# A change to a kernel

A Trainium2 kernel in Tile for eight cores. Each change is traced through the code before it is run; then its result is given, and at the end why.

## The inputs

From the reference program:

~~~python
kernel_name = 'mk_adj_resnorm_d2_adj_r2_01cb90'
~~~

The reference program's inputs, by name, type and shape, before any split over the cores:

~~~text
x: bfloat16 [128, 128, 128]
adj: bfloat16 [128, 128]
L0_gnn_W1: bfloat16 [256, 128]
L0_gnn_b1: bfloat16 [256]
L0_gnn_g1: bfloat16 [256]
L0_gnn_be1: bfloat16 [256]
L0_gnn_W2: bfloat16 [128, 256]
L0_gnn_b2: bfloat16 [128]
L0_gnn_g2: bfloat16 [128]
L0_gnn_be2: bfloat16 [128]
L1_gnn_Wg0: bfloat16 [128, 128]
L1_gnn_bg0: bfloat16 [128]
L1_gnn_Wg1: bfloat16 [128, 128]
L1_gnn_bg1: bfloat16 [128]
L1_gnn_Wih: bfloat16 [4, 512, 128]
L1_gnn_Whh: bfloat16 [4, 512, 128]
L1_gnn_bih: bfloat16 [4, 512]
L1_gnn_bhh: bfloat16 [4, 512]
~~~

## The kernel

This version passes the check below.

~~~python
from concourse import mybir
from concourse.masks import make_identity
BF = mybir.dt.bfloat16
F32 = mybir.dt.float32
ACT = mybir.ActivationFunctionType
ALU = mybir.AluOpType
AX = mybir.AxisListType
GROUPS = [list(range(8))]
EPS = 1e-5
NB = 16
NG = 4
GB = NB // NG
ROWS = 16384.0
GATE = {"i": (0, 0), "o": (1, 3), "f": (2, 1), "g": (3, 2)}
LAG = 7
def input_shard_spec():
    return {"x": (("core_a", "core_b", "hbm"), None, None)}
def kernel(tc, ins, outs):
    nc = tc.nc
    out = outs[0]
    pe, dve, act, pool = nc.tensor, nc.vector, nc.scalar, nc.gpsimd
    def mm(o, l, r, start, stop=True):
        pe.matmul(o, l, r, start=start, stop=stop, skip_group_check=True)
    with (
        tc.sbuf_pool(name="const", bufs=1) as cp,
        tc.sbuf_pool(name="work", bufs=3) as wp,
        tc.psum_pool(name="psg", bufs=3) as psg,
        tc.psum_pool(name="pss", bufs=2) as pss,
    ):
        def big():
            return psg.tile([128, 1024], F32, name="g")
        def small(shape=None, dt=F32):
            return pss.tile(shape or [128, 512], dt, name="s")
        act.preload_act_table_set("sigmoid_and_others")
        adjn = cp.tile([128, 128], BF, name="adjn")
        nc.sync.dma_start(out=adjn[:], in_=ins["adj"][:, :])
        x = cp.tile([128, NB, 128], BF, name="x")
        for i in range(4):
            eng = nc.scalar if i % 2 == 0 else nc.sync
            eng.dma_start(out=x[:, 4 * i:4 * i + 4, :], in_=ins["x"][4 * i:4 * i + 4].rearrange("b n d -> n b d"))
        w1n = cp.tile([128, 2, 128], BF, name="w1n")
        nc.scalar.dma_start(out=w1n[:], in_=ins["L0_gnn_W1"].rearrange("(c p) d -> p c d", p=128))
        w2n = cp.tile([128, 256], BF, name="w2n")
        nc.sync.dma_start(out=w2n[:], in_=ins["L0_gnn_W2"][:, :])
        wihn = cp.tile([128, 4, 4, 128], BF, name="wihn")
        nc.sync.dma_start(out=wihn[:], in_=ins["L1_gnn_Wih"].rearrange("s (p r) h -> p s r h", r=4))
        idf = cp.tile([128, 128], F32, name="idf")
        make_identity(nc, idf[:])
        idx = cp.tile([128, 129], BF, name="idx")
        dve.memset(idx[:, 128:129], 1.0)
        dve.tensor_copy(idx[:, 0:128], idf[:])
        idb = idx[:, 0:128]
        noti = cp.tile([128, 128], F32, name="noti")
        dve.tensor_scalar(noti[:], idf[:], -1.0, 1.0, op0=ALU.mult, op1=ALU.add)
        mhalf = cp.tile([128, 16], F32, name="mhalf")
        dve.memset(mhalf[:], -0.5)
        onec = cp.tile([128, 1], F32, name="onec")
        dve.memset(onec[:], 1.0)
        yr = cp.tile([128, NB, 132], BF, name="yr")
        dve.memset(yr[:, :, 128:129], 1.0)
        vec = cp.tile([6, 128], BF, name="vec")
        nc.gpsimd.dma_start(out=vec[0:2, :], in_=ins["L0_gnn_g1"].rearrange("(c p) -> c p", p=128))
        nc.gpsimd.dma_start(out=vec[2:4, :], in_=ins["L0_gnn_be1"].rearrange("(c p) -> c p", p=128))
        nc.gpsimd.dma_start(out=vec[4:5, :], in_=ins["L0_gnn_g2"].rearrange("(c p) -> c p", p=128))
        nc.gpsimd.dma_start(out=vec[5:6, :], in_=ins["L0_gnn_be2"].rearrange("(c p) -> c p", p=128))
        ap = small([128, 129])
        mm(ap[:], adjn[:], idx[:], True)
        junk = cp.tile([128, 128], F32, name="junk")
        dg = cp.tile([128, 2], F32, name="dg")
        dve.scalar_tensor_tensor(junk[:], adjn[:], 1.0, noti[:], ALU.mult, ALU.mult, accum_out=dg[:, 0:1])
        dve.scalar_tensor_tensor(dg[:, 1:2], ap[:, 128:129], 1.0, dg[:, 0:1], ALU.add, ALU.add)
        dinv = cp.tile([128, 1], F32, name="dinv")
        pool.tensor_tensor(dinv[:], dg[:, 1:2], mhalf[:, 0:1], ALU.pow)
        ant = cp.tile([128, 128], F32, name="ant")
        dve.tensor_tensor(ant[:], ap[:, 0:128], idf[:], ALU.add)
        adjT = cp.tile([128, 128], BF, name="adjT")
        dve.tensor_copy(adjT[:], ap[:, 0:128])
        bT = cp.tile([128, 128], BF, name="bT")
        dve.tensor_scalar(bT[:], ant[:], dinv[:], None, op0=ALU.mult)
        for i in range(2):
            ps = big()
            for j in range(2):
                k = 2 * i + j
                mm(ps[:, 512 * j:512 * j + 512], bT[:], x[:, 4 * k:4 * k + 4, :], True)
                o = yr[:, 4 * k:4 * k + 4, 0:128]
                src = ps[:, 512 * j:512 * j + 512].rearrange("p (b d) -> p b d", d=128)
                if j == 0:
                    act.activation(o, src, ACT.Copy, scale=dinv[:, 0:1])
                else:
                    dve.tensor_scalar(o, src, dinv[:], None, op0=ALU.mult)
        gp = small([128, 129])
        for b in range(NB):
            mm(gp[:], yr[:, b, 0:128], yr[:, b, 0:129], b == 0, b == NB - 1)
        ps = small([128, 256], BF)
        for c in range(2):
            pe.transpose(ps[:, 128 * c:128 * c + 128], w1n[:, c, :], idb)
        w1f = cp.tile([128, 256], F32, name="w1f")
        act.copy(w1f[:], ps[:])
        w1t = cp.tile([128, 256], BF, name="w1t")
        act.copy(w1t[:], ps[:])
        gs = cp.tile([128, 129], F32, name="gs")
        dve.tensor_copy(gs[:], gp[:])
        tp = small([128, 260])
        mm(tp[:, 0:256], gs[:, 0:128], w1f[:], True)
        sp = big()
        for c in range(2):
            mm(sp[:, c:c + 1], w1f[:, 128 * c:128 * c + 128], gs[:, 128:129], c == 0)
        pr = cp.tile([128, 256], F32, name="pr")
        dve.tensor_tensor(pr[:], tp[:, 0:256], w1f[:], ALU.mult)
        for c in range(2):
            mm(sp[:, 2 + c:3 + c], pr[:, 128 * c:128 * c + 128], onec[:], False)
        st1 = cp.tile([128, 4], F32, name="st1")
        dve.tensor_scalar(st1[:], sp[:, 0:4], 1.0 / ROWS, None, op0=ALU.mult)
        ev1 = cp.tile([128, 8, 4], F32, name="ev1")
        ev2 = cp.tile([128, 8, 2], F32, name="ev2")
        ev3 = [cp.tile([128, 8, 512], BF, name="ev3_%d" % g) for g in range(NG)]
        with tc.collective(replica_groups=GROUPS, shared_outs=[ev1[:], ev2[:]] + [e[:] for e in ev3], sems=2 + NG) as cc:
            def bcast(dst, src, k):
                inc = cc.remote_dma_broadcast_einops(dst[:], src[:], remote_sem=cc.sems[k], repeat="R p f -> S p R f")
                cc.wait_inc(cc.sems[k], inc, acquire=[dst[:]])
            bcast(ev1, st1, 0)
            cen = cp.tile([128, 128], BF, name="cen")
            dve.tensor_scalar(cen[:], idf[:], 1.0 / 128, None, op0=ALU.subtract)
            dmat = cp.tile([128, 128], F32, name="dmat")
            dve.tensor_scalar(dmat[:], idf[:], dinv[:], None, op0=ALU.mult)
            an = cp.tile([128, 128], F32, name="an")
            dve.tensor_tensor(an[:], adjn[:], idf[:], ALU.add)
            ps = small([128, 128])
            mm(ps[:], an[:], dmat[:], True)
            ahT = cp.tile([128, 128], BF, name="ahT")
            dve.tensor_scalar(ahT[:], ps[:], dinv[:], None, op0=ALU.mult)
            yT = cp.tile([128, NB, 128], BF, name="yT")
            for i in range(4):
                ps = small()
                for b in range(4):
                    mm(ps[:, 128 * b:128 * b + 128], x[:, 4 * i + b, :], ahT[:], True)
                (act.copy if i % 2 else dve.tensor_copy)(
                    yT[:, 4 * i:4 * i + 4, :], ps[:].rearrange("p (b n) -> p b n", n=128))
            ps = small([128, 6], BF)
            pe.transpose(ps[:], vec[:], idb[0:6, 0:6])
            vc = cp.tile([128, 6], F32, name="vc")
            act.copy(vc[:], ps[:])
            def bn_coeffs(ev, n, gam, bet, nm):
                s = cp.tile([128, 2 * n], F32, name=nm + "s")
                dve.tensor_reduce(s[:], ev[:].rearrange("p r f -> p f r"), AX.X, ALU.add)
                m2 = cp.tile([128, n], F32, name=nm + "m2")
                dve.tensor_tensor(m2[:], s[:, 0:n], s[:, 0:n], ALU.mult)
                var = cp.tile([128, n], F32, name=nm + "v")
                dve.scalar_tensor_tensor(var[:], s[:, n:2 * n], EPS, m2[:], ALU.add, ALU.subtract)
                rstd = cp.tile([128, n], F32, name=nm + "r")
                pool.tensor_tensor(rstd[:], var[:], mhalf[:, 0:n], ALU.pow)
                sc = cp.tile([128, n], F32, name=nm + "sc")
                dve.tensor_tensor(sc[:], rstd[:], gam, ALU.mult)
                ms = cp.tile([128, n], F32, name=nm + "ms")
                dve.tensor_tensor(ms[:], s[:, 0:n], sc[:], ALU.mult)
                sh = cp.tile([128, n], F32, name=nm + "sh")
                dve.tensor_tensor(sh[:], bet, ms[:], ALU.subtract)
                return sc, sh
            s1, t1 = bn_coeffs(ev1, 2, vc[:, 0:2], vc[:, 2:4], "b1")
            ps = small([128, 256], BF)
            for c in range(2):
                pe.transpose(ps[:, 128 * c:128 * c + 128], w2n[:, 128 * c:128 * c + 128], idb)
            w2t = cp.tile([128, 2, 128], BF, name="w2t")
            act.copy(w2t[:], ps[:].rearrange("p (c o) -> p c o", c=2))
            hT = cp.tile([128, 2, 2048], BF, name="hT")
            bst = cp.tile([128, 4, 6], F32, name="bst")
            yTf = yT[:].rearrange("p b n -> p (b n)")
            for k in range(4):
                ps = big()
                for c in range(2):
                    mm(ps[:, 512 * c:512 * c + 512], w1t[:, 128 * c:128 * c + 128], yTf[:, 512 * k:512 * k + 512], True)
                act.activation(hT[:, 0, 512 * k:512 * k + 512], ps[:, 0:512], ACT.Relu, bias=t1[:, 0:1], scale=s1[:, 0:1])
                if k % 2 == 0:
                    act.activation(hT[:, 1, 512 * k:512 * k + 512], ps[:, 512:1024], ACT.Relu, bias=t1[:, 1:2], scale=s1[:, 1:2])
                else:
                    tmp = wp.tile([128, 512], BF, name="rl")
                    dve.tensor_scalar(tmp[:], ps[:, 512:1024], s1[:, 1:2], t1[:, 1:2], op0=ALU.mult, op1=ALU.add)
                    dve.tensor_scalar(hT[:, 1, 512 * k:512 * k + 512], tmp[:], 0.0, None, op0=ALU.max)
                po = small()
                for c in range(2):
                    mm(po[:], w2t[:, c, :], hT[:, c, 512 * k:512 * k + 512], c == 0, c == 1)
                dve.bn_stats(bst[:, k, :], po[:])
            mv = cp.tile([128, 2], F32, name="mv")
            dve.bn_aggr(mv[:], bst[:].rearrange("p k s -> p (k s)"))
            st2 = cp.tile([128, 2], F32, name="st2")
            mm2 = cp.tile([128, 1], F32, name="mm2")
            dve.scalar_tensor_tensor(mm2[:], mv[:, 0:1], mv[:, 0:1], mv[:, 1:2], ALU.mult, ALU.add)
            dve.tensor_scalar(st2[:, 0:1], mv[:, 0:1], 0.125, None, op0=ALU.mult)
            dve.tensor_scalar(st2[:, 1:2], mm2[:], 0.125, None, op0=ALU.mult)
            bcast(ev2, st2, 1)
            wg = cp.tile([128, 2, 128], BF, name="wg")
            nc.sync.dma_start(out=wg[:, 0, :], in_=ins["L1_gnn_Wg0"][:, :])
            nc.scalar.dma_start(out=wg[:, 1, :], in_=ins["L1_gnn_Wg1"][:, :])
            whhn = cp.tile([128, 3, 4, 128], BF, name="whhn")
            nc.sync.dma_start(out=whhn[:], in_=ins["L1_gnn_Whh"][1:4].rearrange("s (p r) h -> p s r h", r=4))
            bias2 = cp.tile([128, 16, 128], BF, name="bias2")
            pool.memset(bias2[:], 0.0)
            nc.gpsimd.dma_start(out=bias2[0:1], in_=ins["L1_gnn_bih"].rearrange("s (g p) -> (s g) p", p=128).unsqueeze(0))
            nc.gpsimd.dma_start(out=bias2[1:2], in_=ins["L1_gnn_bhh"].rearrange("s (g p) -> (s g) p", p=128).unsqueeze(0))
            bgb = cp.tile([128, 2, 256], BF, name="bgb")
            pool.memset(bgb[:], 0.0)
            nc.gpsimd.dma_start(out=bgb[:, 0, 128:256], in_=ins["L1_gnn_bg0"].rearrange("(o p) -> o p", o=1).to_broadcast([128, 128]))
            nc.gpsimd.dma_start(out=bgb[:, 1, 128:256], in_=ins["L1_gnn_bg1"].rearrange("(o p) -> o p", o=1).to_broadcast([128, 128]))
            ones = cp.tile([128, 512], BF, name="ones")
            pool.memset(ones[:], 1.0)
            xT = cp.tile([128, NB, 128], BF, name="xT")
            for i in range(2):
                ps = small([128, 1024], BF)
                for b in range(8):
                    pe.transpose(ps[:, 128 * b:128 * b + 128], x[:, 8 * i + b, :], idb)
                (act.copy if i else dve.tensor_copy)(
                    xT[:, 8 * i:8 * i + 8, :], ps[:].rearrange("p (b n) -> p b n", n=128))
            ccw = cp.tile([128, 256], BF, name="ccw")
            dve.tensor_copy(ccw[:, 0:128], cen[:])
            ps = small([128, 128])
            mm(ps[:], cen[:], wg[:, 0, :], True)
            dve.tensor_copy(ccw[:, 128:256], ps[:])
            wihT = cp.tile([128, 4, 512], BF, name="wihT")
            whhT = cp.tile([128, 4, 512], BF, name="whhT")
            for dst, src, s, so in [(wihT, wihn, k, 0) for k in range(4)] + [(whhT, whhn, k, 1) for k in range(1, 4)]:
                ps = small([128, 512], BF)
                for r in range(4):
                    pe.transpose(ps[:, 128 * r:128 * r + 128], src[:, s - so, r, :], idb)
                act.copy(dst[:, s, :].rearrange("h (p r) -> h r p", r=4), ps[:].rearrange("h (r p) -> h r p", r=4))
            s2, t2 = bn_coeffs(ev2, 1, vc[:, 4:5], vc[:, 5:6], "b2")
            w2s = cp.tile([128, 256], BF, name="w2s")
            dve.tensor_scalar(w2s[:], w2n[:], s2[:], None, op0=ALU.mult)
            ps = small()
            for c in range(2):
                mm(ps[:, 256 * c:256 * c + 256], w2s[:, 128 * c:128 * c + 128], ccw[:], True)
            xt2 = cp.tile([128, NB, 128], BF, name="xt2")
            dve.tensor_scalar(xt2[:], xT[:], t2[:], None, op0=ALU.add)
            mz = cp.tile([128, 2, 256], BF, name="mz")
            act.copy(mz[:, 0, :], ps[:, 0:256])
            dve.tensor_copy(mz[:, 1, :], ps[:, 256:512])
            def step(hc, p, j, bs, state):
                nb = len(bs)
                nw = 128 // p
                n = nb * nw
                win = hc[:, bs[0]:bs[0] + nb, 0:nw * p].rearrange("h b (k j) -> h b k j", j=p)
                ps = big()
                per = 256 if n > 128 else 128
                gt = ps[:, 0:4 * per].rearrange("h (s n) -> h s n", s=4)
                names = ["i", "o", "g"] if j == 0 else ["i", "o", "f", "g"]
                seen = set()
                for nm in names:
                    slot, blk = GATE[nm]
                    o = gt[:, slot, 0:n]
                    bank = slot * per // 512
                    w = slice(128 * blk, 128 * blk + 128)
                    mm(o.rearrange("h (b k) -> h b k", b=nb), wihT[:, p - 1, w], win[:, :, :, j], bank not in seen, False)
                    seen.add(bank)
                    mm(o, bias2[:, 4 * (p - 1) + blk, :], ones[:, 0:n], False, j == 0)
                if j:
                    for nm in names:
                        slot, blk = GATE[nm]
                        mm(gt[:, slot, 0:n], whhT[:, p - 1, 128 * blk:128 * blk + 128], state["h"][:, 0:n], False, True)
                ga = wp.tile([128, 4, 256], BF, name="ga", bufs=6)
                ns = 2 if j == 0 else 3
                act.activation(ga[:, 0:ns, 0:n], gt[:, 0:ns, 0:n], ACT.Sigmoid)
                act.activation(ga[:, 3, 0:n], gt[:, 3, 0:n], ACT.Tanh)
                yield
                c = wp.tile([128, 256], BF, name="c", bufs=10)
                if j == 0:
                    dve.tensor_tensor(c[:, 0:n], ga[:, 0, 0:n], ga[:, 3, 0:n], ALU.mult)
                else:
                    fc = wp.tile([128, 256], BF, name="fc", bufs=6)
                    dve.tensor_tensor(fc[:, 0:n], ga[:, 2, 0:n], state["c"][:, 0:n], ALU.mult)
                    ig = wp.tile([128, 256], BF, name="ig", bufs=6)
                    dve.tensor_tensor(ig[:, 0:n], ga[:, 0, 0:n], ga[:, 3, 0:n], ALU.mult)
                    dve.tensor_tensor(c[:, 0:n], ig[:, 0:n], fc[:, 0:n], ALU.add)
                th = wp.tile([128, 256], BF, name="th", bufs=6)
                act.activation(th[:, 0:n], c[:, 0:n], ACT.Tanh)
                if j == p - 1:
                    dve.tensor_tensor(win[:, :, :, j], ga[:, 1, 0:n].rearrange("h (b k) -> h b k", b=nb),
                                      th[:, 0:n].rearrange("h (b k) -> h b k", b=nb), ALU.mult)
                else:
                    h = wp.tile([128, 256], BF, name="h", bufs=10)
                    dve.tensor_tensor(h[:, 0:n], ga[:, 1, 0:n], th[:, 0:n], ALU.mult)
                    state["h"] = h
                state["c"] = c
                yield
            def group(g):
                zv = [big() for _ in range(2)]
                ss = wp.tile([128, 4], F32, name="ss")
                sq = wp.tile([128, 128], BF, name="sq")
                for q in range(4):
                    b = GB * g + q
                    o = zv[q // 2][:, 512 * (q % 2):512 * (q % 2) + 256]
                    mm(o, xt2[:, b, :], ccw[:], True, False)
                    mm(o, hT[:, 0, 128 * b:128 * b + 128], mz[:, 0, :], False, False)
                    mm(o, hT[:, 1, 128 * b:128 * b + 128], mz[:, 1, :], False, True)
                    act.activation(sq[:], o[:, 0:128], ACT.Square, accum_out=ss[:, q:q + 1])
                var = wp.tile([128, 4], F32, name="var")
                dve.tensor_scalar(var[:], ss[:], 1.0 / 128, EPS, op0=ALU.mult, op1=ALU.add)
                rstd = wp.tile([128, 4], F32, name="rstd")
                pool.tensor_tensor(rstd[:], var[:], mhalf[:, 0:4], ALU.pow)
                yield
                zvs = wp.tile([128, 4, 256], BF, name="zvs")
                for q in range(4):
                    o = zv[q // 2][:, 512 * (q % 2):512 * (q % 2) + 256]
                    dve.scalar_tensor_tensor(zvs[:, q, :], o, rstd[:, q:q + 1], bgb[:, 0, :], ALU.mult, ALU.add)
                p1 = small()
                for q in range(4):
                    mm(p1[:, 128 * q:128 * q + 128], zvs[:, q, 128:256], adjT[:], True)
                h1 = wp.tile([128, 512], BF, name="h1")
                dve.tensor_scalar(h1[:], p1[:], 0.0, None, op0=ALU.max)
                yield
                p2 = small()
                for q in range(4):
                    mm(p2[:, 128 * q:128 * q + 128], h1[:, 128 * q:128 * q + 128], wg[:, 1, :], True)
                g1 = wp.tile([128, 4, 128], BF, name="g1")
                dve.tensor_tensor(g1[:], p2[:].rearrange("p (b n) -> p b n", n=128),
                                  bgb[:, 1, 128:256].unsqueeze(1).to_broadcast([128, 4, 128]), ALU.add)
                yield
                p3 = small()
                for q in range(4):
                    mm(p3[:, 128 * q:128 * q + 128], g1[:, q, :], adjT[:], True)
                hc = wp.tile([128, GB, 128], BF, name="hc", bufs=4)
                dve.tensor_scalar(hc[:], p3[:].rearrange("p (b n) -> p b n", n=128), 0.0, None, op0=ALU.max)
                yield
                a, b = step(hc, 1, 0, [0, 1], {}), step(hc, 1, 0, [2, 3], {})
                for _ in range(2):
                    next(a)
                    next(b)
                    yield
                pt = small([128, 512], BF)
                for q in range(4):
                    pe.transpose(pt[:, 128 * q:128 * q + 128], zvs[:, q, 0:128], idb)
                x1T = wp.tile([128, 512], BF, name="x1T", bufs=4)
                dve.tensor_copy(x1T[:], pt[:])
                for p in (2, 3, 4):
                    state = {}
                    for j in range(p):
                        yield from step(hc, p, j, [0, 1, 2, 3], state)
                pf = small()
                hcf = hc[:].rearrange("h b (k r) -> h (b k) r", r=4)
                x1f = x1T[:].rearrange("h (k r) -> h k r", r=4)
                ss = wp.tile([128, 4], F32, name="ss2")
                sq = wp.tile([128, 512], BF, name="sq2")
                for r in range(4):
                    o = pf[:, 128 * r:128 * r + 128]
                    mm(o, x1f[:, :, r], cen[:], True, False)
                    mm(o, hcf[:, :, r], cen[:], False, True)
                act.activation(sq[:], pf[:], ACT.Square)
                dve.tensor_reduce(ss[:], sq[:].rearrange("p (r d) -> p r d", r=4), AX.X, ALU.add)
                var = wp.tile([128, 4], F32, name="var2")
                dve.tensor_scalar(var[:], ss[:], 1.0 / 128, EPS, op0=ALU.mult, op1=ALU.add)
                rstd = wp.tile([128, 4], F32, name="rstd2")
                pool.tensor_tensor(rstd[:], var[:], mhalf[:, 0:4], ALU.pow)
                ob = cp.tile([128, 512], BF, name="ob%d" % g)
                dve.tensor_tensor(ob[:].rearrange("p (r d) -> p r d", r=4), pf[:].rearrange("p (r d) -> p r d", r=4),
                                  rstd[:].unsqueeze(2).to_broadcast([128, 4, 128]), ALU.mult)
                bcast(ev3[g], ob, 2 + g)
                ov = out.rearrange("b n d -> (b n d)").rearrange("(R g p f) -> g p R f", R=8, g=NG, p=128)
                nc.sync.dma_start(out=ov[g], in_=ev3[g][:])
                yield
            gens = [(g, group(g)) for g in range(NG)]
            tick = 0
            while gens:
                for item in list(gens):
                    if tick >= LAG * item[0] and next(item[1], "end") == "end":
                        gens.remove(item)
                tick += 1
~~~

## The check

Each version is built for the chip and then run in the instruction-level simulator with its race detector on. The run must end, and the outputs must be finite and agree with the reference within bounds. A version can fail by a data race, a semaphore race, a deadlock, NaN or inf, wrong values, a read of memory that it has not written, or a refusal by the build. The simulator fills memory that was never written with NaN and refuses most reads of bytes that still belong to an earlier tile. Tile gives a tile its slot at its first write; tiles of one tag take their slots in the order in which the code first writes them, while other ready work may be reordered; a deadlock over slots is found when the kernel is built.

## Change 1, to the kernel above

~~~diff
--- before.py
+++ after.py
@@ -12,7 +12,7 @@
 GB = NB // NG
 ROWS = 16384.0
 GATE = {"i": (0, 0), "o": (1, 3), "f": (2, 1), "g": (3, 2)}
-LAG = 7
+LAG = 2
 def input_shard_spec():
     return {"x": (("core_a", "core_b", "hbm"), None, None)}
 def kernel(tc, ins, outs):
~~~

### Trace

1. The diff has one hunk: `LAG = 7` becomes `LAG = 2`. It is used only in `if tick >= LAG * item[0] and next(...)`. No shape, pool size, semaphore or index changes. What moves is the code order of the four `group(g)` generators, and so the tile lifetimes under the tags of `wp` (3 buffers unless given), `psg` ("g", 3) and `pss` ("s", 2).

2. Segments of one group, counted from its own first tick:
   - t0: `zv`, `rstd`.
   - t1: `zvs`, `p1`, `h1`.
   - t2: `p2`, `g1`.
   - t3: `p3`, `hc`.
   - t4 and t5: the two halves of the two p=1 steps.
   - t6: `pt`, `x1T`, then the first half of p=2, j=0.
   - t7 to t23: the remaining halves of p=2, 3, 4 (2+3+4 = 9 steps, 18 halves, t6 to t23).
   - t24: `pf`, `ob`, `bcast`.

   Group g now runs segment k at tick 2g+k. First halves fall in even segments and second halves in odd ones. The new lag is even, so all groups share that parity.

3. Could "zvs" with 3 slots deadlock? It is written at t1 and last read at t6 by `pe.transpose(pt..., zvs[:, q, 0:128], idb)`. Lifetimes in ticks are: g0 1–6, g1 3–8, g2 5–10, g3 7–12. The fourth first write is at tick 7, needing g0's slot. Its last read is traced at tick 6, earlier in code, and depends on nothing of group 3. All three slots are occupied at ticks 5 and 6, but the fourth writer only waits on earlier work. This closes with no slot to spare.

4. Could the 3 "g" PSUM slots (two banks each) close a cycle? `zv` takes two at t0, held until the `zvs` reads at t1. At tick 2g the older groups run before group g in list order. At tick 2g+1 they are in t3, t5 or t7, none of which calls `big()`. No "g" tile is first written between a `zv` pair and its last read. Each step's `ps` is read by `ACT.Sigmoid` and `ACT.Tanh` before its yield, even in t4 where `a` and `b` each take one. With lag 7, group 0's t8 took the third slot between group 1's t0 and t1; the new schedule is looser here.

5. Is "ga" (6) enough with all groups stepping in the same ticks? At tick 10, g0 is in t10, g1 in t8, g2 in t6 and g3 in t4, which writes two: five tiles. Tick 11 runs only second halves, reading all five and writing no `ga`. At tick 12 each group writes one. The peak is five of six.

6. "c" and "h" (10 each): group 0's `c` from tick 11 is read by the `fc` multiply at tick 13, before group 0 writes its next `c`. Between them come g1, g2 and two from g3, four tiles. Group 2's `c` of tick 11 sees two from g3 and then g0 and g1 at tick 13, again four. In a steady trip such as tick 19, three other tiles intervene. `h` is read one tick after its write, with at most three others between. `fc`, `ig` and `th` live inside one segment, so six slots suffice.

7. The rest: `rstd` lives from t0 to t1, `h1` from t1 to t2, `g1` from t2 to t3. Starts are two ticks apart, so each tag has one live holder. `hc` and `x1T` live long but have `bufs=4` for four groups. `ss`, `sq`, `var`, and the `ss2`, `sq2`, `var2`, `rstd2` set end in their own segment. Each `small()` (`p1`, `p2`, `p3`, `pt`, `pf`) is consumed before the next is traced.

8. Do values move between groups? `state` is a fresh dict per p, `hc` belongs to one generator, and the in-place `win` write stays ordered within it. In `step`, accumulation uses a start per bank through `seen`, and each "g" tile owns its two banks. The Trainium skill's PSUM page says `first_mm` clears a whole bank of bits; no other tile's open group shares those banks, so interleaving cannot clear a foreign sum.

9. Broadcasts come at ticks 24, 26, 28 and 30, still in order 0 to 3, each with `cc.sems[2 + g]`, its own `ev3[g]` and its own `ob%d`. No two of a core's broadcasts share an entry of `cc.sems`, and all cores run the same order. The last generator ends at tick 31 and `gens` empties.

10. Weighing: no fault was found. The riskiest new access is group 3's write of `zvs` into group 0's slot at tick 7, closed by group 0's `pt` transposes at tick 6. The forecast is a pass; the remaining doubt is scheduling behaviour around the full "zvs" tag.

Verdict before the run: it passes the check (chance of passing: 91 in 100).

### Result

The version passed the check.

## Why change 1 passed

A near version deadlocked:

~~~text
concourse.bass_interp.DeadlockException: Deadlock detected!
Tile zvs_563 (needed by I-564, InstTensorScalarPtr from kernel.py::302) is waiting for a slot of tag 'zvs' (without tag= or offset=, a tile's tag is its name) of pool 'work' (bufs=3); all of that tag's slots are held by zvs_527, zvs_539, zvs_551.
If the tiles on a line above must be live at the same time, raise bufs= for their tag or give some of them another tag.
Core 0, ins I-565, InstTensorScalarPtr from kernel.py::302 deadlocked waiting for instruction I-564, InstTensorScalarPtr from kernel.py::302 to start in instruction I-565
[cut]
~~~

From that version to this one:

~~~diff
--- before.py
+++ after.py
@@ -13,5 +13,5 @@
 ROWS = 16384.0
 GATE = {"i": (0, 0), "o": (1, 3), "f": (2, 1), "g": (3, 2)}
-LAG = 0
+LAG = 2
 def input_shard_spec():
     return {"x": (("core_a", "core_b", "hbm"), None, None)}
~~~

The tightest place is the "zvs" tag of pool `work` (`bufs=3`). Each group writes `zvs` in its second segment and last reads it in its seventh, at `pe.transpose(pt[:, 128 * q:128 * q + 128], zvs[:, q, 0:128], idb)`. With `LAG = 2`, `tick >= LAG * item[0]` puts group 3's first write at tick 7 and group 0's transposes at tick 6. The read that frees the slot therefore comes earlier in code than the write that needs it, and waits on nothing of group 3.

With `LAG = 0`, all four groups write `zvs` at tick 1. The message says that `zvs_563` waits while `zvs_527`, `zvs_539` and `zvs_551` hold every slot. The printed part of the message does not show the rest of the cycle; the code and the first-write rule stated in the check give it. Group 0's `pt` shares the tag "s" with group 3's `p1`; `p1` then comes first in code and needs the missing `zvs`, so the freeing transposes cannot be moved ahead of it. The deciding rule is that tiles of one tag are first written in code order; the message supplies the full tag.

The "g" tag holds as well: a group's `zv` pair is read at its next tick, when older groups are in segments without `big()`.

On a chip. No chip run of this version is shown, and a pass in the simulator leaves that open.

The trace in hindsight. The forecast was right. Step 3 decided it: "zvs" lifetimes 1–6, 3–8, 5–10 and 7–12 recount correctly, and the fourth write falls after the first release. It did not name the link through tag "s" that makes code order binding; that link is read from the code, since the printed `LAG = 0` message names only "zvs". The other counts also recount: 18 halves from t6 to t23, five "ga" tiles at tick 10, four other "c" tiles between a write and its read, broadcasts at ticks 24 to 30. The pass settles the doubt in step 10 about the full "zvs" tag, for the checker.

To carry over. When a change alters the stagger of interleaved generators, work out for each tag whether the last read that frees a slot stands earlier in code than the first write that needs it, and whether that read sits behind another tag's tile which depends on the waiting write.
